# A change to a kernel

A Trainium2 kernel in Tile. Each change is traced through the code before it is run; then its result is given, and at the end why.

## The inputs

From the reference program:

~~~python
kernel_name = 'mk_gnn_preln_d1_gnn_r8_08bc4e'
_drawn_inputs = setup_inputs
def setup_inputs(seed: int=0):
    np.random.seed(seed)
    _w = jnp.asarray
    def _rec_inputs():
        import jax
        import jax.numpy as jnp
        _gk = jax.random.key(seed)
        x = -0.0003713 + 1 * jax.random.normal(jax.random.fold_in(_gk, 1), (12500, 128), jnp.float32)
        _s = jax.random.randint(jax.random.fold_in(_gk, 2), (200000,), 0, 12500, jnp.int32)
        _d = jax.random.randint(jax.random.fold_in(_gk, 3), (200000,), 0, 12500, jnp.int32)
        _loop = jnp.arange(12500, dtype=jnp.int32)
        src = jnp.concatenate([_s, _d, _loop])
        dst = jnp.concatenate([_d, _s, _loop])
        _o = jnp.argsort(dst, stable=True)
        src = src[_o]
        dst = dst[_o]
        edge_attr_48 = -4.21973e-05 + 0.999841 * jax.random.normal(jax.random.fold_in(_gk, 12), (412500, 48), jnp.float32)
        return (x, src, dst, edge_attr_48)
    x, src, dst, edge_attr_48 = _rec_inputs()
    def _L0_gnn_setup():
        import jax, jax.numpy as jnp
        import numpy as np
        N_NODES = 12500
        N_EDGES = 200000
        NODE_DIM = 128
        EDGE_DIM = 48
        GLOBAL_DIM = 64
        N_GRAPHS = 64
        HIDDEN = 256
        key = jax.random.key(seed)
        ks = jax.random.split(key, 9)
        nodes = jax.random.normal(ks[0], (N_NODES, NODE_DIM), dtype=jnp.float32)
        edges = jax.random.normal(ks[1], (N_EDGES, EDGE_DIM), dtype=jnp.float32)
        edge_index = jax.random.randint(ks[2], (2, N_EDGES), 0, N_NODES, dtype=jnp.int64)
        batch = jnp.sort(jax.random.randint(ks[3], (N_NODES,), 0, N_GRAPHS, dtype=jnp.int64))
        graph_globals = jax.random.normal(ks[4], (N_GRAPHS, GLOBAL_DIM), dtype=jnp.float32)
        in_dim = NODE_DIM + EDGE_DIM + GLOBAL_DIM
        s1 = 1.0 / np.sqrt(in_dim)
        s2 = 1.0 / np.sqrt(HIDDEN)
        W1 = jax.random.uniform(ks[5], (in_dim, HIDDEN), minval=-s1, maxval=s1, dtype=jnp.float32)
        b1 = jax.random.uniform(ks[6], (HIDDEN,), minval=-s1, maxval=s1, dtype=jnp.float32)
        W2 = jax.random.uniform(ks[7], (HIDDEN, NODE_DIM), minval=-s2, maxval=s2, dtype=jnp.float32)
        b2 = jax.random.uniform(ks[8], (NODE_DIM,), minval=-s2, maxval=s2, dtype=jnp.float32)
        return {'nodes': nodes, 'edges': edges, 'edge_index': edge_index, 'batch': batch, 'graph_globals': graph_globals, 'W1': W1, 'b1': b1, 'W2': W2, 'b2': b2}
    _L0_gnn_all = _L0_gnn_setup()
    _L0_gnn_in = {k: v for k, v in _L0_gnn_all.items() if k in ('graph_globals', 'W1', 'b1', 'W2', 'b2')}
    del _L0_gnn_all
    return {'x': x, 'src': src, 'dst': dst, 'edge_attr_48': edge_attr_48, 'L0_gnn_graph_globals': _L0_gnn_in['graph_globals'], 'L0_gnn_W1': _L0_gnn_in['W1'], 'L0_gnn_b1': _L0_gnn_in['b1'], 'L0_gnn_W2': _L0_gnn_in['W2'], 'L0_gnn_b2': _L0_gnn_in['b2']}
def setup_inputs(seed=0):
    import zlib
    import numpy as np
    out = dict(_drawn_inputs(seed))
    spreads = {}
    factors = {'L0_gnn_b1': 4.149}
    for name, (base, spread) in spreads.items():
        noise = np.random.default_rng([zlib.crc32(name.encode()), seed]).standard_normal(out[name].shape)
        drawn = base * np.exp(spread * noise) if base else spread * noise
        out[name] = jnp.asarray(drawn.astype(out[name].dtype))
    for name, factor in factors.items():
        out[name] = (out[name] * factor).astype(out[name].dtype)
    return out
~~~

## The kernel

This version passes the check below. Parts that the changes do not touch are left out, as marked.

~~~python
from contextlib import ExitStack
from itertools import groupby
import concourse.bass as bass
import concourse.tile as tile
from concourse import mybir
from concourse.bass import ds
from concourse._compat import with_exitstack
from concourse.masks import make_identity
F32 = mybir.dt.float32
I32 = mybir.dt.int32
AF = mybir.ActivationFunctionType
OP = mybir.AluOpType
# ... lines 13 to 15 left out
P = 128
EPS = 1e-5
T = 6
CE = P * T
CG = 4
GE = CG * CE
GI = 11
IE = GI * GE
IN = 1024
BN = 512
R = 4
ZP = 64
# ... lines 28 to 30 left out
WIN = 186
# ... lines 32 to 35 left out
SLOTS = [(1, 6), (2, 7), (3, 8), (4, 9), (5,), (10, 11)]
NS = len(SLOTS)
HI = 64
# ... lines 39 to 41 left out
    for bank, lo, hi in ((0, 0, BN), (1, BN, 2 * BN), (0, 2 * BN, 3 * BN)):
# ... lines 43 to 46 left out
class Flow:
    def __init__(self, nc, tc):
        self.nc, self.tc = nc, tc
        self.of = {"PE": nc.tensor, "ACT": nc.scalar, "DVE": nc.vector, "POOL": nc.gpsimd, "SP": nc.sync}
        self.seq = []
        self.at = None
    def op(self, eng, name, reads, writes, emit, dma=False, late=None, other=None):
        self.seq.append(dict(eng=eng, name=name, r=tuple(reads), w=tuple(writes), emit=emit, dma=dma, it=self.at, late=late or {}, other=other))
# ... lines 55 to 57 left out
    def order(self, loop):
        lo, hi = loop
        writer, readers, count = {}, {}, {}
        domain = lambda o: "D:" + o["name"] if o["dma"] else o["eng"]
        knows = {e: {} for e in self.of}
        self.body, self.ahead = {}, {e: {} for e in self.of}
        self.first = {}
        for n, o in enumerate(self.seq):
            o["n"] = n
            count[o["name"]] = count.get(o["name"], 0) + 1
            o["count"] = count[o["name"]]
            self.first.setdefault(o["name"], o)
        inside = lambda o: o["it"] is not None and lo <= o["it"] <= hi
        names = {o["name"] for o in self.seq if inside(o)}
        for o in self.seq:
            e, known = o["eng"], knows[o["eng"]]
            def learn(d):
                for k, v in d["knew"].items():
                    known[k] = max(known.get(k, -1), v)
                known[domain(d)] = max(known.get(domain(d), -1), d["n"])
            deps = {}
            for k in o["r"] + o["w"]:
                if k in writer:
                    deps[writer[k]["n"]] = writer[k]
            for k in o["w"]:
                for d in readers.get(k, ()):
                    deps[d["n"]] = d
            o["waits"] = []
            if inside(o):
                for name, back in self.body.get(o["name"], []):
                    for d in self.at_name(name, o["it"] - back):
                        learn(d)
            for n in sorted(deps, reverse=True):
                d = deps[n]
                if known.get(domain(d), -1) >= d["n"]:
                    continue
                if domain(d) == e == domain(o) == "PE":
                    continue
                if not inside(o):
                    o["waits"].append(d)
                elif d["name"] in names:
                    self.body.setdefault(o["name"], []).append((d["name"], o["it"] - d["it"]))
                else:
                    self.ahead[e][d["name"]] = max(self.ahead[e].get(d["name"], 0), d["count"])
                learn(d)
            o["knew"] = dict(known)
# ... lines 104 to 110 left out
        waited |= {n for w in self.body.values() for n, _ in w} | {n for w in self.ahead.values() for n in w}
        made, self.sem, self.rank = {}, {}, {}
        for o in self.seq:
# ... lines 114 to 116 left out
            key = n if n in names or o["dma"] else o["eng"]
            if key not in made:
                made[key] = [self.tc.alloc_semaphore(key.replace(".", "_")), 0]
            self.sem[n] = made[key][0]
            made[key][1] += 1
            self.rank[n, o["count"]] = made[key][1]
        self.extra = {n: 0 for n in waited}
# ... lines 124 to 134 left out
    def unit(self, name):
        return 16 if self.first[name]["dma"] else 1
    def prepare(self, eng):
        for n, k in sorted(self.extra.items()):
            if k and self.first[n]["eng"] == eng:
                self.of[eng].sem_inc(self.sem[n], k * self.unit(n))
    def emit(self, o, waits, i, form=None):
        eng = self.of[o["eng"]]
        late = [(o["late"][n], s, v) for n, s, v in waits if n in o["late"]]
        waits = [(s, v) for n, s, v in waits if n not in o["late"]]
        alone = o["eng"] == "POOL" and not o["dma"]
        for s, v in waits[0 if alone else 1:]:
            eng.wait_ge(s, v)
# ... lines 148 to 152 left out
        if o["name"] in self.sem:
            made[-1].then_inc(self.sem[o["name"]], self.unit(o["name"]))
    def value(self, d):
        return (self.rank[d["name"], d["count"]] + self.extra[d["name"]]) * self.unit(d["name"])
    def straight(self, some):
        for o in some:
            self.emit(o, [(d["name"], self.sem[d["name"]], self.value(d)) for d in o["waits"]], o["it"])
    def run(self):
        lo, hi = self.loop
        nc = self.nc
        start = [o for o in self.seq if o["it"] is None or o["it"] < lo]
        body = [o for o in self.seq if o["it"] == lo]
        end = [o for o in self.seq if o["it"] is not None and o["it"] > hi]
        j = nc.tensor.alloc_register("turn")
        nc.tensor.reg_mov(j, 0)
        for e in self.of:
            self.prepare(e)
        self.straight([o for o in start if o["eng"] != "PE"])
        regs = {}
        for o in body:
            for n, back in self.body.get(o["name"], []):
                u = self.unit(n)
                key = (o["eng"], u, (self.at_lo[n] - lo - back + self.extra[n]) * u)
                if key not in regs:
# ... lines 177 to 185 stand in the diff
                u = self.unit(n)
                waits.append((n, self.sem[n], regs[(o["eng"], u, (self.at_lo[n] - lo - back + self.extra[n]) * u)]))
            self.emit(o, waits, i, form)
        def count(e):
            for (f, u, _), r in regs.items():
                if e == f:
                    self.of[e].reg_add(r, r, u)
        others = [e for e in self.of if e != "PE"]
        for e in others:
            ahead(e)
        until = {o["name"]: o["it"] for o in self.seq if o["it"] is not None and lo <= o["it"] <= hi}
        with nc.Fori(lo, hi + 1, 1, engines=[self.of[e].engine for e in others]) as i:
            for e in others:
                mine = [o for o in body if o["eng"] == e]
                for (until_, other), some in groupby(mine, lambda o: (until[o["name"]], tuple(sorted(o["other"] or {})))):
                    some = list(some)
                    with ExitStack() as last:
                        if other or until_ < hi:
                            last.enter_context(self.of[e].If(i < min(other, default=until_ + 1)))
                        for o in some:
                            repeat(o, i)
                    for k in other:
                        with self.of[e].If(i == k):
                            for o in some:
                                repeat(o, i, k)
                count(e)
        own = [o for o in body if o["eng"] == "PE"]
        pe = nc.tensor
        blocks = {}
        def part(name, over, come=True):
# ... lines 216 to 257 stand in the diff
    N, D = x.shape
    E, DE = edge_attr.shape
    G = graph_globals.shape[1]
    H = W1.shape[1]
    NCH = -(-E // CE)
    NFULL = E // CE
    TAIL = E - NFULL * CE
    TP = TAIL // T
    NB = -(-NCH // P)
    NH = H // P
    WA = 64
    with tc.tile_pool(name="any", bufs=1) as ap, tc.tile_pool(name="ps_any", bufs=1, space=PSUM) as pp:
        ident = ap.tile([P, P], F32, name="g_ident")
# ... lines 271 to 284 left out
        def block(c, rows):
            at = slice(c, c + rows) if isinstance(c, int) else ds(c, rows)
# ... lines 287 to 295 left out
            for t in range(T):
                pt = pp.tile([P, P], F32, name="g_pt")
# ... lines 298 to 303 left out
        full, rows = NFULL - b, NCH - b
# ... lines 305 to 313 left out
        def windows(ev, rv, c):
            lo, hi = [nc.values_load(row[0:1, c], min_val=0, max_val=N - 1,
# ... lines 316 to 319 left out
            with tc.For_i(lo, hi + 1, WA) as at:
                at = nc.s_assert_within(at, 0, N - 1, skip_runtime_bounds_check_because="at most hi")
# ... lines 322 to 338 left out
        w1h = ap.tile([D, H], F32, name="g_w1h")
        w1a = ap.tile([DE, H], F32, name="g_w1a")
        w1u = ap.tile([G, H], F32, name="g_w1u")
        w2 = ap.tile([P, NH, D], F32, name="g_w2")
        b1_sb = ap.tile([P, NH], F32, name="g_b1")
        u = ap.tile([G, 1], F32, name="g_u")
        b2_sb = ap.tile([P, D], F32, name="g_b2")
# ... lines 346 to 358 left out
        def rows_of(v, a, m):
            return (v[a:a + m] if isinstance(a, int) else v[ds(a, m)])
# ... lines 361 to 412 left out
):
    nc = tc.nc
    N, D = x.shape
    E, DE = edge_attr.shape
    G = graph_globals.shape[1]
    H = W1.shape[1]
    NH = H // P
    NIT = E // IE
    NCH = -(-E // CE)
    NFULL = E // CE
    TAIL = E - NFULL * CE
    TP = TAIL // T
    NG = -(-NCH // CG)
    NB = -(-NCH // P)
# ... lines 427 to 436 left out
    const = sbufs.enter_context(tc.tile_pool(name="const", bufs=1))
# ... lines 438 to 440 left out
    S = [bank("s0"), bank("s1")]
    agg = [bank("ax"), bank("ay")]
    pt = bank("pt")
    ph = [bank("ph0"), bank("ph1")]
    po = bank("po")
# ... lines 446 to 449 left out
    off = const.tile([P, (NIT + 1) * GI + 1], F32)
# ... lines 451 to 457 left out
    near, far_ = [[v for v in edge if v[3] == bk] for bk in (1, 0)]
    assert sum(v[2] for v in near) == sum(v[2] for v in far_) == WIN
    pln = const.tile([P, WIN], F32)
    plf = const.tile([P, WIN], F32)
    ssf = const.tile([P, 2, DE], F32)
    ss = [const.tile([P, len(p), DE], F32, name=f"ss{s}") for s, p in enumerate(SLOTS)]
    two = (("a", R), ("b", R))
    xt = [const.tile([P, r, D], F32, name=f"x{k}") for k, r in two]
    xn = [const.tile([P, r, D], F32, name=f"xn{k}") for k, r in two]
    hT = [const.tile([P, r, P], F32, name=f"ht{k}") for k, r in two]
    ag = [const.tile([P, r, n], F32, name=f"ag{k}") for k, r, n in (("s", R, P), ("r", R, RP))]
    hid = [const.tile([P, NH, R, n], F32, name=f"hid{k}") for k, n in (("a", P), ("b", P), ("r", ZP))]
# ... lines 470 to 473 left out
    RD = R * D
    hold = [const.tile([P, (NIT + 2) * RD], F32, name=f"hold{k}") for k in ("a", "b")]
    assert (NB + DF) * CE <= NIT * RD
    ssr = const.tile([P, 2, DE], F32)
    w1h = const.tile([D, H], F32)
    w1a = const.tile([P, H], F32)
    w1u = const.tile([G + 1, H], F32)
    w2 = const.tile([P, NH, D], F32)
    u = const.tile([G + 1, 1], F32)
    b2_sb = const.tile([P, D], F32)
    bias = const.tile([P, NH], F32)
    ident = const.tile([P, P], F32)
# ... lines 486 to 489 left out
    base = const.tile([P, NIT + 1, GI], F32)
    nmod_i = const.tile([P, 1], I32)
    nmod = const.tile([P, 1], F32)
    nofar = const.tile([P, 1], F32)
# ... lines 494 to 500 stand in the diff
    mf = [const.tile([P, P // CG], F32, name=f"mf{k}") for k in range(NB)]
    vv = const.tile([P, NB * P // CG], F32)
    wcol = const.tile([P, 1], F32)
    wmax = const.tile([1, 1], F32)
    f = Flow(nc, tc)
    op = f.op
    A, B, Z = 0, 1, 2
    def dma(eng, name, reads, writes, dst_ap, src_ap, other=None):
        def emit(i):
            with nc.allow_non_contiguous_dma(reason="small pieces"):
                return [f.of[eng].dma_start(dst_ap(i) if callable(dst_ap) else dst_ap, src_ap(i) if callable(src_ap) else src_ap)]
        op(eng, name, reads, writes, emit, dma=True, other=other)
    def load_dst(b, tail=False):
        rows = min(P, NCH - b * P)
        full = min(P, NFULL - b * P)
        d = di[b]
        k = f"di{b}"
        if not tail:
# ... lines 519 to 527 stand in the diff
        for k, g in enumerate(SLOTS[s]):
            if only not in (None, k):
                continue
            dma("SP", f"le{s}.{k}", [], [f"e{s}.{k}"], e[s][:, k * CG:(k + 1) * CG],
                lambda i, g=g: span(edge_attr, i, lambda i: (i + j) % NIT * IE + g * GE, GE).rearrange("(c p t) d -> p c (t d)", p=P, t=T))
    FULL = NFULL - (NIT * GI + 1) * CG
    def load_rest():
        at = (NIT * GI + 1) * GE
        dma("SP", "lez", [], ["e0.0", "e0.1"], e[0][:, :FULL], edge_attr[at:at + FULL * CE].rearrange("(c p t) d -> p c (t d)", p=P, t=T))
# ... lines 537 to 554 stand in the diff
        return rows, min(P // CG, NG - b * P // CG), b * P // CG
    def dst_1(b):
        rows, n, g0 = dst_shape(b)
        d = di[b]
        k = f"di{b}"
        src = [k] + ([k + "r", k + "s"] if b == NB - 1 else [])
        op("DVE", f"fc{b}", src, [f"fc{b}"], lambda i: [nc.vector.tensor_copy(fc[b][:rows], d[:rows, 0:1])])
        k = b % DF
        op("DVE", f"df{b}", src + [f"fc{b}"], [f"df{k}"], lambda i: [
            nc.vector.tensor_scalar(df[k][:rows], d[:rows], fc[b][:rows], (V - 1) / 2, OP.subtract, OP.subtract)])
        op("DVE", f"mf{b}", [f"fc{b}", "m4"], [f"mf{b}"], lambda i: [nc.vector.tensor_scalar(mf[b][:rows], m4[:rows], fc[b][:rows], None, OP.mult)])
    def dst_2(b):
        rows, n, g0 = dst_shape(b)
        ob, ok = agg[0], "of"
        op("PE", f"of{b}", [f"mf{b}", "aq"], [ok], lambda i: [
            nc.tensor.matmul(ob[:, g0:g0 + n], aq[:rows].rearrange("c k n -> c (k n)"), mf[b][:rows, :n], start=True, stop=True, skip_group_check=True)])
        dv = df[b % DF].rearrange("c (p t) -> c t p", t=T)
        rv = rel[:, :, b * P:b * P + rows]
        for t0 in range(0, T, 3):
            key, bk = (("PT", pt), ("PH0", ph[0]), ("PO", po))[(2 * b + t0 // 3) % 3]
            pv = bk[:, :3 * P].rearrange("p (t c) -> p t c", t=3)
            op("PE", f"td{b}.{t0}", [f"df{b % DF}", "ident"], [key],
               lambda i, t0=t0, pv=pv: [nc.tensor.transpose(pv[:, t, :rows], dv[:rows, t0 + t, :], ident[:rows, :rows]) for t in range(3)])
            op("ACT", f"cd{b}.{t0}", [key], [f"rel{b}.{t0}"], lambda i, t0=t0, pv=pv: [nc.scalar.copy(rv[:, t0:t0 + 3], pv[:, :, :rows])])
# ... lines 579 to 587 left out
        op("DVE", "fa", [f"rel{b}.{t0}" for b in range(NB) for t0 in (0, 3)], ["far"], lambda i: [nc.vector.tensor_reduce(
            far, rel[:, :, :NCH], AX.XY, OP.max, apply_absolute_value=True)])
    def verdict_0():
        v0 = NG - 1
        live = NV * (NCH - v0 * CG)
        vs = [f"vv{b}" for b in range(NB)]
        op("DVE", "w0", vs, ["worst1"], lambda i: [nc.vector.tensor_reduce(worst[:, 0:1], vv[:, :v0], AX.X, OP.max, apply_absolute_value=True)])
        op("DVE", "w1", vs, ["worst2"], lambda i: [nc.vector.tensor_reduce(worst[:live, 1:2], vv[:live, v0:NG], AX.X, OP.max, apply_absolute_value=True)])
        f.chain("DVE", "w2", ["worst1", "worst2"], ["worst"],
            lambda: nc.vector.tensor_reduce(worst[:, 2:3], worst[:, 0:2], AX.X, OP.max),
            lambda: nc.vector.tensor_scalar(worst[:, 2:3], worst[:, 2:3], -(WIN - V) / 2, None, OP.add))
    def verdict_1():
        farthest()
        f.chain("DVE", "wc", ["worst", "far"], ["wcol"],
            lambda: nc.vector.tensor_scalar(wcol, far, -(V - 1) / 2, None, OP.add),
            lambda: nc.vector.tensor_tensor(wcol, wcol, worst[:, 2:3], OP.max))
    def verdict_2():
        op("PE", "wt", ["wcol", "ident"], ["PO"], lambda i: [nc.tensor.transpose(po[:1, :P], wcol, ident)])
# ... lines 606 to 608 left out
    def cols(ap, i, a, n):
        return ap[:, ds(a(i), n)] if not isinstance(i, int) else ap[:, a(i):a(i) + n]
    def fetch(j):
        it = (f.at or 0) + j
        g0, g1 = it * GI + 1, min(NG, (it + 1) * GI + 1)
        m = GI * CG
        blocks = [b for b in range(NB) if b * P < g1 * CG and (b + 1) * P > g0 * CG]
        rv = rel_i.rearrange("p g (c t) -> p (g c) t", t=T)
        at = lambda i: ((i + j) * GI + 1) * CG
        op("DVE", "fr", ["relz"] + [f"rel{b}.{t0}" for b in blocks for t0 in (0, 3)], ["rel_i"], lambda i: [nc.vector.tensor_scalar(
            rv, (rel[:, :, at(i):at(i) + m] if isinstance(i, int) else rel[:, :, ds(at(i), m)]).rearrange("p t c -> p c t"),
            0.0, None, OP.add)])
    def fetch_off(j):
        it = (f.at or 0) + j
        g0, g1 = it * GI + 1, min(NG, (it + 1) * GI + 1)
        blocks = [b for b in range(NB) if b * P < g1 * CG and (b + 1) * P > g0 * CG]
        op("DVE", "fo", ["offz"] + [f"off{b}" for b in blocks], ["off_i"], lambda i: [nc.vector.tensor_scalar(
            off_i, cols(off, i, lambda i: (i + j) * GI + 1, GI), 0.0, None, OP.add)])
    def onehot(name, o, reads, r):
        k, n = r.shape[1], r.shape[2]
        ov = o.rearrange("p (k n) v -> p k n v", k=k)
        op("DVE", f"oh{name}", reads + ["iota_v"], [f"oh{name}"], lambda i: [nc.vector.tensor_tensor(
            ov, iota_v[:, None, None, :].to_broadcast([P, k, n, V]), r[:, :, :, None].to_broadcast([P, k, n, V]), OP.is_equal)])
# ... lines 632 to 634 left out
    def onehots(s):
        g = SLOTS[s]
        onehot(s, oh[s], ["rel_i"], rel_i[:, g[0] - 1:g[0]] if len(g) == 1 else rel_i[:, g[0] - 1:g[1]:g[1] - g[0]])
    def split(name, o, some, reads, value):
        emits, c = [], 0
        for j, frm, w, _, _ in some:
            emits.append((c, j, frm, w))
            c += w
        op("DVE", name, reads + ["iota_w"], [name], lambda i: [
            nc.vector.tensor_scalar(o[:, c:c + w], iota_w[:, frm:frm + w], value(j), None, OP.is_equal) for c, j, frm, w in emits])
    def places_near():
        split("pln", pln, near, ["off_i"], lambda j: off_i[:, SLOTS[-1][j] - 1:SLOTS[-1][j]])
    def places_far():
        split("plf", plf, far_, ["off_i"], lambda j: off_i[:, SLOTS[-1][j] - 1:SLOTS[-1][j]])
    def place_ends(sides):
        todo = []
        for side in sides:
            sv, pv, some = ((ss[5], pln, near), (ssf, plf, far_))[side]
# ... lines 653 to 656 left out
        todo.sort(key=lambda v: (v[0], 1 - v[1]))
# ... lines 658 to 664 left out
    def places(s):
        windows(s, pl[s], ["off_i"], [off_i[:, v - 1:v] for v in SLOTS[s]])
# ... lines 667 to 675 left out
    def sums(s):
        m = len(SLOTS[s])
        add_up(s, s % 2, oh[s], e[s], ss[s], [f"e{s}.{j}" for j in range(m)], m * CG)
    def place(s, fresh=(), part=None):
        groups, sv, pv = SLOTS[s], ss[s], pl[s]
        todo = [(n, j) + v for j, g in enumerate(groups) for n, v in enumerate(pieces(g)) if part is None or v[0] == part]
        todo.sort(key=lambda v: v[2] if len(groups) == 1 else (v[0] if v[1] == 0 else 1 - v[0], v[1]))
# ... lines 683 to 693 left out
    def stats(k):
        op("DVE", f"st{k}", [f"x{k}"], [f"st{k}"], lambda i: [nc.vector.bn_stats(st[:, k * R + r], xt[k][:, r]) for r in range(R)])
    def variance():
        s, v = sm, st
        op("DVE", "sm0", [f"st{k}" for k in (A, B)], ["sma"], lambda i: [
            nc.vector.tensor_tensor(s[:, 0:2], v[:, :, 1:3].rearrange("p r c -> p c r"), v[:, :, 4:6].rearrange("p r c -> p c r"), OP.add)])
        op("DVE", "sm1", [f"st{k}" for k in (A, B)], ["smb"], lambda i: [
            nc.vector.tensor_tensor(s[:, 2], v[:, :, 1], v[:, :, 4], OP.subtract)])
        f.chain("DVE", "sm2", ["sma"], ["smb"],
            lambda: nc.vector.tensor_tensor(s[:, 2], s[:, 2], s[:, 2], OP.mult),
            lambda: nc.vector.scalar_tensor_tensor(s[:, 3], s[:, 2], D / 4.0, s[:, 1], OP.mult, OP.add))
    def root():
        op("ACT", "sq", ["smb", "eps"], ["sc"], lambda i: [nc.scalar.activation(sc, sm[:, 3], AF.Sqrt, bias=eps, scale=1.0 / D)])
    def shift():
        f.chain("DVE", "sh", ["sma"], ["sc", "sh"],
            lambda: nc.vector.reciprocal(sc, sc),
            lambda: nc.vector.scalar_tensor_tensor(sh, sm[:, 0], -0.5, sc, OP.mult, OP.mult))
    def norm(k, some=range(R)):
        c = k * R
        for r in some:
# ... lines 714 to 729 stand in the diff
        op(eng, f"ag{k}", [f"bk{k % 2}"], [f"ag{k}"], lambda i: [
            copy(ag[k // 2][h:h + DE], agg[k % 2][h:h + DE, :n * R].rearrange("p (c r) -> p r c", r=R))])
    def layer_x(name, key, o, k, a, first=True):
        src = hT[A][:, :, Z0:ZP] if k == Z else hT[k]
        op("PE", f"hh{name}", [f"hT{k % 2}", "w1h"], [key], lambda i: [
            nc.tensor.matmul(o, w1h[:, a * P:(a + 1) * P], src, start=first, stop=False, skip_group_check=True)])
    def layer_e(name, key, o, k, a):
        h = HI * (k % 2)
        op("PE", f"ha{name}", [f"ag{k}", "w1a", "w1b"], [key], lambda i: [
            nc.tensor.matmul(o, w1a[h:h + DE, a * P:(a + 1) * P], ag[k // 2][h:h + DE], start=False, stop=True, skip_group_check=True)])
    def relu(name, key, o, k, a):
        h = hid[k][:, a, :, Z0:] if k == Z else hid[k][:, a]
        op("ACT", f"hi{name}", [key, "bias"] + ["hidz"] * (k == Z), [f"hid{k}.{a}"], lambda i: [
            nc.scalar.activation(h, o, AF.Relu, bias=bias[:, a:a + 1])])
    middle = [(a, k) + v for a, bs in ((1, (("PT", pt), ("PO", po))), (0, (("PH0", ph[0]), ("PH1", ph[1])))) for k, v in enumerate(bs)]
    def layers(fn, some=range(2 * NH)):
        for n in some:
            a, k, key, bk = middle[n]
# ... lines 748 to 756 stand in the diff
        n = P // ZP
        for h in range(R // n):
# ... lines 759 to 789 stand in the diff
            out=ident, in_=ident, compare_op=OP.not_equal, fill=1.0, base=0, pattern=[[-1, P]], channel_multiplier=1), ["ident"])
        pool("s5z", ["ssf"], lambda: nc.gpsimd.memset(ssf[:, 0], 0.0))
        pool("io0", ["nmod_i"], lambda: nc.gpsimd.iota(nmod_i, pattern=[[0, 1]], base=0, channel_multiplier=1))
        pool("io1", ["iota_v"], lambda: nc.gpsimd.iota(iota_v, pattern=[[2, V]], base=1 - V, channel_multiplier=0, allow_small_or_imprecise_dtypes=True))
        pool("io2", ["base"], lambda: nc.gpsimd.iota(base, pattern=[[IN, NIT + 1], [GSTEP, GI]], base=(WIN - V) // 2 - BACK, channel_multiplier=0,
                                                     allow_small_or_imprecise_dtypes=True))
        pool("io3", ["iota_w"], lambda: nc.gpsimd.iota(iota_w, pattern=[[1, WIN]], base=0, channel_multiplier=0, allow_small_or_imprecise_dtypes=True))
        pool("offz", ["offz"], lambda: nc.gpsimd.memset(off[:, NG:], 0.0))
        dma("POOL", "lw1u", [], ["w1u"], w1u[:G], W1[D + DE:D + DE + G])
# ... lines 799 to 809 stand in the diff
            lambda: nc.vector.tensor_copy(nmod, nmod_i),
            lambda: nc.vector.tensor_scalar(nofar, nmod, float(V), 4096.0, OP.is_ge, OP.mult),
            lambda: nc.vector.tensor_tensor(nmod, nmod, nofar, OP.add))
        op("DVE", "m4", ["ident"], ["m4"], lambda i: [nc.vector.tensor_reduce(m4, ident.rearrange("c (g k) -> c g k", k=CG), AX.X, OP.add)])
        f.chain("DVE", "aq", ["ident"], ["a4", "aq"],
# ... lines 815 to 959 stand in the diff
        for a in range(NH):
            layer_e(f"z{a}", "S0", zr[a], Z, a)
        for a in range(NH):
            relu(f"z{a}", "S0", zr[a], Z, a)
        verdict_2()
        second(B, ph[1], "PH1", -1)
        store("sob", B, NIT - 1, "ACT")
        second_z(pt, "PT")
        store_z("SP")
        for e_ in f.of:
            op(e_, f"rb{e_}", ["bad"], [], lambda i, e_=e_: [f.of[e_].reg_load(flag_of[f.of[e_].engine], bad[0:1, 0:1])])
# ... lines 971 to 973 left out
    for it in range(NIT):
        body(it)
    epilogue()
# ... lines 977 to 983 stand in the diff
        f.run()
    isbad = nc.snap(flags, min_val=0, max_val=1)
    sbufs.close()
    with tc.If(isbad >= 1, label="skip"):
        general(tc, x, dst, edge_attr, graph_globals, W1, b1, W2, b2, out)
_INS = ["x", "dst", "edge_attr_48", "L0_gnn_graph_globals", "L0_gnn_W1", "L0_gnn_b1", "L0_gnn_W2", "L0_gnn_b2"]
# ... lines 990 to 1010 left out
~~~

## The check

Each version is built for the chip and then run in the instruction-level simulator with its race detector on. The run must end, and the outputs must be finite and agree with the reference within bounds. A version can fail by a data race, a semaphore race, a deadlock, NaN or inf, wrong values, a read of memory that it has not written, or a refusal by the build. The simulator fills memory that was never written with NaN and refuses most reads of bytes that still belong to an earlier tile. Tile gives a tile its slot at its first write; tiles of one tag take their slots in the order in which the code first writes them, while other ready work may be reordered; a deadlock over slots is found when the kernel is built. The race detector takes semaphore waits and drains, with what follows from them, as order. Queue order serves between TensorE's matmuls and transposes, except in the row-tile case below; on another engine it does not order a compute instruction's write after an earlier compute instruction's read, whatever the distance. It also counts as data races, when nothing orders them, two engines on one PSUM bank and 32-partition quadrant, reads included; two matmuls from different row tiles of one tiling mode into one bank and quadrant; and two Pool instructions in which different Q7 cores both read or both write the same 16 partitions, the cores being counted from each operand's start partition. A wait on an engine's compute instruction covers its earlier compute instructions. Most reads of SBUF or PSUM bytes last written under another tensor's name are refused, padding included.

## Change 1, to the kernel above

~~~diff
--- before.py
+++ after.py
@@ -177,9 +177,10 @@
                     r = self.of[o["eng"]].alloc_register(f"w_{o['eng']}_{len(regs)}")
                     self.of[o["eng"]].reg_mov(r, key[2] + lo * u)
                     regs[key] = r
-        def ahead(e):
+        def ahead(e, late=False):
             for n, c in sorted(self.ahead[e].items()):
-                self.of[e].wait_ge(self.sem[n], (self.rank[n, c] + self.extra[n]) * self.unit(n))
+                if (e == "PE" and n in self.weights) == late:
+                    self.of[e].wait_ge(self.sem[n], (self.rank[n, c] + self.extra[n]) * self.unit(n))
         def repeat(o, i, form=None):
             waits = []
             for n, back in self.body.get(o["name"], []):
@@ -216,42 +217,77 @@
             if come:
                 pe.br("pe_" + name)
             blocks[name] = nc.switch_bb("pe_" + name, parent=blocks[over]) if over else nc.switch_bb("pe_" + name)
-        stop = self.stop
+        def either(under, yes, no):
+            pe.br_lt(j, under, on_true="pe_" + yes, on_false="pe_" + no)
+        cut = [o["name"] for o in own].index(self.mark)
         todo = [o for o in start if o["eng"] == "PE"]
-        turn = [o["name"] for o in own].index(self.turn)
         half = [o["name"] for o in todo].index(self.half)
+        n = 4
+        turns = hi - lo + 1
         part("head", None)
         pe.reg_add(j, j, 1)
-        pe.br_cmp(j, 5, "pe_second", "pe_early", "IS_GE")
+        pe.br_cmp(j, n + 1, "pe_second", "pe_early", "IS_GE")
         part("second", "head", False)
-        for o in own[turn:]:
+        for o in own[cut:]:
             repeat(o, None)
         count("PE")
         pe.br("pe_gate")
         part("early", "head", False)
-        pe.br_cmp(j, 2, "pe_early1", "pe_touch", "IS_GE")
+        either(2, "early3", "early1")
         part("early1", "early", False)
-        pe.br_lt(j, 3, on_true="pe_work0", on_false="pe_early2")
+        either(3, "work0", "early2")
         part("work0", "early1", False)
         self.straight(todo[:half])
-        pe.br("pe_head")
+        pe.br("pe_early3")
         part("early2", "early1", False)
-        pe.br_lt(j, 4, on_true="pe_at_stop", on_false="pe_work1")
+        either(4, "work1", "early3")
         part("work1", "early2", False)
         self.straight(todo[half:])
         ahead("PE")
+        pe.br("pe_early3")
+        part("early3", "early", False)
+        either(2, "head", "early4")
+        part("early4", "early3", False)
         pe.br("pe_gate")
-        part("touch", "early", False)
+        part("gate", "head", False)
+        either(n, "at_stop", "gate1")
+        part("gate1", "gate", False)
+        either(n + turns, "first", "after")
+        part("first", "gate1", False)
+        at = "first"
+        for name, some in groupby(own[:cut], lambda o: o["name"]):
+            some = list(some)
+            if name == self.stop:
+                part("at_stop", "gate")
+                either(3, "head", "at_stop1")
+                part("at_stop1", "at_stop", False)
+                either(n, "if_" + self.brief[0], "go")
+                part("go", "at_stop1", False)
+                at = "go"
+            if name not in self.brief:
+                for o in some:
+                    repeat(o, None)
+                continue
+            first = name == self.brief[0]
+            part("if_" + name, "at_stop1" if first else at)
+            either(n + 1, "brief_" + name, "whole_" + name)
+            at = "if_" + name
+            part("brief_" + name, at, False)
+            if first:
+                either(n, "head", "brief")
+                part("brief", "brief_" + name, False)
+                ahead("PE", True)
+            for o in some:
+                if o["name"] in self.sem:
+                    pe.sem_inc(self.sem[o["name"]], 1)
+            pe.br("pe_both_" + name)
+            part("whole_" + name, at, False)
+            for o in some:
+                repeat(o, None)
+            part("both_" + name, at)
+            at = "both_" + name
         pe.br("pe_head")
-        part("gate", "head", False)
-        for o in own[:turn]:
-            if o["name"] == stop:
-                part("at_stop", "head")
-                pe.br_lt(j, 4, on_true="pe_head", on_false="pe_go")
-                part("go", "at_stop", False)
-            repeat(o, None)
-        pe.br_lt(j, hi - lo + 4, on_true="pe_head", on_false="pe_after")
-        part("after", "go", False)
+        part("after", "gate1", False)
         self.straight(end)
 def general(tc, x, dst, edge_attr, graph_globals, W1, b1, W2, b2, out):
     nc = tc.nc
@@ -494,7 +530,7 @@
     m4 = const.tile([P, P // CG], F32)
     a4 = const.tile([P, CG], F32)
     aq = const.tile([P, CG, NV], F32)
-    spare = hold[0][:, RD:]
+    spare = hold[0][:, 2 * RD:]
     di = [spare[:, b * CE:(b + 1) * CE].bitcast(I32) for b in range(NB)]
     df = [spare[:, (NB + k) * CE:(NB + k + 1) * CE] for k in range(DF)]
     fc = [const.tile([P, 1], F32, name=f"fc{k}") for k in range(NB)]
@@ -519,9 +555,9 @@
             dma("SP", f"ld{b}", [], [k], d[:full], dst[b * P * CE:(b * P + full) * CE].rearrange("(c e) -> c e", e=CE))
         elif full < rows:
             n = CE // TAIL
-            dma("ACT", f"ld{b}r", [], [k + "r"], d[full:rows, :n * TAIL].rearrange("a (n e) -> a n e", e=TAIL),
+            dma("SP", f"ld{b}r", [], [k + "r"], d[full:rows, :n * TAIL].rearrange("a (n e) -> a n e", e=TAIL),
                 dst[None, None, E - TAIL:E].to_broadcast([1, n, TAIL]))
-            dma("ACT", f"ld{b}s", [], [k + "s"], d[full:rows, n * TAIL:], dst[None, E - TAIL:E - TAIL + CE - n * TAIL])
+            dma("SP", f"ld{b}s", [], [k + "s"], d[full:rows, n * TAIL:], dst[None, E - TAIL:E - TAIL + CE - n * TAIL])
     def span(ap, i, a, n):
         return ap[ds(a(i), n)] if not isinstance(i, int) else ap[a(i):a(i) + n]
     def load_e(s, j, only=None):
@@ -537,18 +573,18 @@
         dma("SP", "lezt", [], ["e0.1", "ezt"], e[0][:TP, FULL], edge_attr[E - TAIL:E].rearrange("(p t) d -> p (t d)", t=T))
     def rows_of(ap, i, a, m, r):
         return span(ap, i, a, m * r).rearrange("(p r) d -> p (r d)", r=r)
-    def load_x(k, n):
+    def load_x(k, n, eng="ACT"):
         rest = lambda i: [nc.scalar.dma_start(xt[A][:ZP].rearrange("p r d -> p (r d)"), x[N - ZP * R:].rearrange("(p r) d -> p (r d)", r=R))]
         none = lambda i: [nc.scalar.nop(nofuse=True)]
-        dma("ACT", f"lx{k}", [], [f"x{k}"], xt[k].rearrange("p r d -> p (r d)"),
+        dma(eng, f"lx{k}", [], [f"x{k}"], xt[k].rearrange("p r d -> p (r d)"),
             lambda i: rows_of(x, i, lambda i: (i + n) % NIT * IN + k * BN, P, R), other={NIT - n: rest if k == A else none})
     def store(name, k, j, eng="SP"):
-        dma(eng, name, [f"hold{k}.{j}"], [], rows_of(out, j, lambda j: j * IN + k * BN, P, R), hold[k][:, j * RD:(j + 1) * RD])
+        dma(eng, name, [f"hold{k}.{j}"], [], rows_of(out, j, lambda j: j * IN + k * BN, P, R), hold[k][:, (j + 1) * RD:(j + 2) * RD])
     def store_z(eng):
         q = Z0 + RP - RP % 16
         for tag, lo, hi in (("", Z0, q), ("t", q, ZP)):
             dma(eng, "soz" + tag, [f"hold{A}.{NIT}"], [], out[N - (ZP - lo) * R:N - (ZP - hi) * R].rearrange("(p r) d -> p (r d)", r=R),
-                hold[A][lo:hi, NIT * RD:(NIT + 1) * RD])
+                hold[A][lo:hi, (NIT + 1) * RD:])
     flat = base.rearrange("p i g -> p (i g)")
     def dst_shape(b):
         rows = min(P, NCH - b * P)
@@ -714,16 +750,14 @@
             op("ACT", f"xn{k}.{r}", [f"x{k}", "sc", "sh"], [f"xn{k}"], lambda i, r=r: [
                 nc.scalar.activation(xn[k][:, r], xt[k][:, r], AF.Relu, bias=sh[:, c + r:c + r + 1], scale=sc[:, c + r:c + r + 1])])
     def held(k, i, j):
-        return cols(hold[k], i, lambda i: (i + j) * RD, RD).rearrange("p (r d) -> p r d", r=R)
+        return cols(hold[k], i, lambda i: (i + 1 + j) * RD, RD).rearrange("p (r d) -> p r d", r=R)
     def add_b(k, n):
         op("POOL", f"xb{k}", [f"x{k}", "b2"] + (["spare"] if k == A and f.at + n > 0 else []), [f"hold{k}.{f.at + n}"], lambda i: [
             nc.gpsimd.tensor_tensor(held(k, i, n), xt[k], b2_sb[:, None, :].to_broadcast([P, R, D]), OP.add)])
-    def turn(k):
-        pv = S[k].rearrange("p (r c) -> p r c", r=R)
-        op("PE", f"tu{k}", [f"xn{k}", "ident"], [f"S{k}"], lambda i: [nc.tensor.transpose(pv[:, r], xn[k][:, r], ident) for r in range(R)])
-    def turned(k):
-        pv = S[k].rearrange("p (r c) -> p r c", r=R)
-        op("ACT", f"hT{k}", [f"S{k}"], [f"hT{k}"], lambda i: [nc.scalar.copy(hT[k], pv)])
+    def turn(k, bk, key):
+        pv = bk.rearrange("p (r c) -> p r c", r=R)
+        op("PE", f"tu{k}", [f"xn{k}", "ident"], [key], lambda i: [nc.tensor.transpose(pv[:, r], xn[k][:, r], ident) for r in range(R)])
+        op("ACT", f"hT{k}", [key], [f"hT{k}"], lambda i: [nc.scalar.copy(hT[k], pv)])
     def sums_out(k, eng="ACT"):
         h, n = HI * (k % 2), RP if k == Z else P
         copy = nc.scalar.copy if eng == "ACT" else nc.vector.tensor_copy
@@ -748,9 +782,8 @@
             fn(f"{k}.{a}", key, bk.rearrange("p (r c) -> p r c", r=R), k, a)
     def second(k, bk, key, j):
         ov = bk.rearrange("p (r d) -> p r d", r=R)
-        for a in reversed(range(NH)):
-            op("PE", f"w2{k}.{a}", [f"hid{k}.{a}", "w2"], [key], lambda i, a=a: [
-                nc.tensor.matmul(ov[:, r], hid[k][:, a, r], w2[:, a], start=(a == NH - 1 and r == 0), stop=True, skip_group_check=True) for r in range(R)])
+        op("PE", f"w2{k}", [f"hid{k}.{a}" for a in range(NH)] + ["w2"], [key], lambda i: [
+            nc.tensor.matmul(ov[:, r], hid[k][:, a, r], w2[:, a], start=(a == 0), stop=(a == NH - 1)) for r in range(R) for a in range(NH)])
         op("DVE", f"ho{k}", [key] + (["spare"] if k == A else []), [f"hold{k}.{f.at + j}"], lambda i: [
             nc.vector.tensor_tensor(held(k, i, j), ov, held(k, i, j), OP.add)])
     def second_z(bk, key):
@@ -759,31 +792,30 @@
             op("PE", f"w2{Z}.{h}", [f"hid{Z}.{a}" for a in range(NH)] + ["w2"], [key], lambda i, h=h: [
                 nc.tensor.matmul(bk[:, h * D:(h + 1) * D], hid[Z][:, a, h * n:(h + 1) * n], w2[:, a], start=(a == 0), stop=(a == NH - 1))
                 for a in range(NH)])
-        rows = hold[A][:ZP, NIT * RD:(NIT + 1) * RD].rearrange("p (h s d) -> p s h d", s=n, d=D)
+        rows = hold[A][:ZP, (NIT + 1) * RD:].rearrange("p (h s d) -> p s h d", s=n, d=D)
         op("DVE", f"ho{Z}", [key], [f"hold{A}.{NIT}"], lambda i: [
             nc.vector.tensor_tensor(rows[:, s], bk[s * ZP:(s + 1) * ZP, :R // n * D].rearrange("p (h d) -> p h d", d=D), rows[:, s], OP.add)
             for s in range(n)])
     def prologue():
         f.at = -1
+        for b in range(NB):
+            load_dst(b)
+            load_dst(b, True)
+        dma("SP", "le5.1", [], ["e5.1"], e[5][:, CG:], edge_attr[:GE].rearrange("(c p t) d -> p c (t d)", p=P, t=T))
+        load_e(0, 1, 0)
         for k in (A, B):
-            load_x(k, 1)
-        for b in range(NB - 1):
-            load_dst(b)
-        load_dst(NB - 1, True)
-        dma("ACT", "lw1h", [], ["w1h"], w1h, W1[0:D])
-        dma("ACT", "lw1a", [], ["w1a"], w1a[0:DE], W1[D:D + DE])
-        dma("ACT", "lw1b", [], ["w1b"], w1a[HI:HI + DE], W1[D:D + DE])
-        dma("ACT", "lw2", [], ["w2"], w2, W2.rearrange("(a p) d -> p a d", p=P))
-        dma("ACT", "lb2", [], ["b2"], b2_sb, b2[None, :].to_broadcast([P, D]))
-        dma("SP", "le5.1", [], ["e5.1"], e[5][:, CG:], edge_attr[:GE].rearrange("(c p t) d -> p c (t d)", p=P, t=T))
-        for s in range(NS):
+            load_x(k, 1, "SP")
+        load_e(0, 1, 1)
+        dma("SP", "lw1h", [], ["w1h"], w1h, W1[0:D])
+        dma("SP", "lb2", [], ["b2"], b2_sb, b2[None, :].to_broadcast([P, D]))
+        for s in range(1, NS):
             for k in (0, 1):
-                if (s, k) == (5, 1):
-                    continue
-                if k < len(SLOTS[s]):
+                if (s, k) != (5, 1) and k < len(SLOTS[s]):
                     load_e(s, 1, k)
-            if s == 0:
-                load_dst(NB - 1)
+            if s == 1:
+                dma("SP", "lw1a", [], ["w1a"], w1a[0:DE], W1[D:D + DE])
+                dma("SP", "lw1b", [], ["w1b"], w1a[HI:HI + DE], W1[D:D + DE])
+                dma("SP", "lw2", [], ["w2"], w2, W2.rearrange("(a p) d -> p a d", p=P))
         pool = lambda name, w, fn, r=(): op("POOL", name, r, w, lambda i: [fn()])
         pool("id0", ["ident"], lambda: nc.gpsimd.memset(ident, 0.0))
         pool("id1", ["ident"], lambda: nc.gpsimd.affine_select(
@@ -799,11 +831,14 @@
         dma("POOL", "lu", [], ["u"], u[:G], graph_globals[0:1].rearrange("a g -> g a"))
         dma("POOL", "lb1", [], ["b1"], w1u[G:], b1[None, :])
         pool("relz", ["relz"], lambda: nc.gpsimd.memset(rel[:, :, NCH:], 0.0))
+        pool("holdz", ["hold0.-1"], lambda: nc.gpsimd.memset(hold[0][:, :RD], 0.0))
+        pool("holdy", ["hold1.-1"], lambda: nc.gpsimd.memset(hold[1][:, :RD], 0.0))
         pool("hidz", ["hidz"], lambda: nc.gpsimd.memset(hid[Z][:, :, :, :Z0], 0.0))
         op("DVE", "c0", [], ["eps", "zero", "worst1", "worst2"], lambda i: [
             nc.vector.memset(zero, 0.0), nc.vector.memset(eps, EPS), nc.vector.memset(worst, 0.0)])
         op("DVE", "u1", [], ["u1"], lambda i: [nc.vector.memset(u[G:], 1.0)])
-        op("DVE", "sz", [], ["bk1"], lambda i: [nc.vector.memset(agg[1][:, :DE], 0.0)])
+        op("DVE", "sz", [], ["bk1", "S0", "S1", "PH0"], lambda i: [
+            nc.vector.memset(v, 0.0) for v in (agg[1][:, :DE], S[0][:, :2 * DE], S[1], ph[0][:, 3 * P:])])
         op("ACT", "c1", ["eps"], ["sc"], lambda i: [nc.scalar.activation(sc[:, 0:1], eps, AF.Sqrt, bias=eps)])
         f.chain("DVE", "nm", [], ["nmod_i", "nmod"],
             lambda: nc.vector.tensor_scalar(nmod_i, nmod_i, NV - 1, None, OP.bitwise_and),
@@ -815,145 +850,120 @@
             lambda: nc.vector.tensor_reduce(a4, ident.rearrange("c (g k) -> c k g", k=CG), AX.X, OP.add),
             lambda: nc.vector.tensor_copy(aq, a4[:, :, None].to_broadcast([P, CG, NV])))
         op("DVE", "c3", ["iota_v"], ["iota_v"], lambda i: [nc.vector.tensor_scalar(iota_v, iota_v, 0.5, None, OP.mult)])
-        dst_1(0)
-        dst_2(0)
-        stats(A)
-        stats(B)
-        variance()
-        root()
-        dst_1(1)
-        shift()
-        norm(A)
-        add_b(A, 1)
-        add_b(B, 1)
-        dst_2(1)
-        fetch(1)
+        for b in range(NB):
+            dst_1(b)
+            dst_2(b)
         onehot(5, oh[5][:, q:], ["rel0.0", "rel0.3"], rel[:, :, :CG].rearrange("p t c -> p c t"))
         op("PE", "su5", ["oh5", "e5.1"], ["bk1"], lambda i: [
             nc.tensor.matmul(agg[1][NV * c:NV * c + V, :DE], oh[5][:, (CG + c) * T + t], e[5][:, CG + c, t * DE:(t + 1) * DE],
                              start=(t == 0), stop=(t == T - 1), skip_group_check=True)
             for t in range(T) for c in range(CG)])
         load_e(5, 1, 1)
-        norm(B)
+        op("ACT", "ssf", ["bk1"], ["ssf", "bk1"], lambda i: [nc.scalar.copy(ssf[:, 1], agg[1][:, :DE])])
+        fetch(1)
         onehots(0)
-        turn(A)
-        turned(A)
-        dst_1(2)
-        dst_2(2)
-        turn(B)
-        turned(B)
-        load_x_next(2)
-        dst_1(3)
-        dst_2(3)
-        dst_1(4)
-        dst_2(4)
-        onehots(1)
         op("PE", "bi", ["w1u", "u", "u1", "b1"], ["of"], lambda i: [
             nc.tensor.matmul(agg[0][:, NG + a:NG + a + 1], w1u[:, a * P:(a + 1) * P], u, start=True, stop=True, skip_group_check=True) for a in range(NH)])
-        layers(layer_x, (0, 1))
-        op("ACT", "ssf", ["bk1"], ["ssf", "bk1"], lambda i: [nc.scalar.copy(ssf[:, 1], agg[1][:, :DE])])
-        onehots(2)
-        onehots(3)
-        onehots(4)
-        onehots(5)
         stats(A)
         stats(B)
         variance()
+        root()
+        onehots(1)
+        shift()
+        norm(A)
+        norm(B)
+        add_b(A, 1)
+        add_b(B, 1)
+        onehots(2)
         dst_3("of", range(NB))
         op("DVE", "bj", ["of"], ["bias"], lambda i: [nc.vector.tensor_scalar(bias, agg[0][:, NG:NG + NH], 0.0, None, OP.add)])
         op("DVE", "spare", [], ["spare", "bk0"] + [f"di{b}" for b in range(NB)] + [f"di{NB - 1}r", f"di{NB - 1}s"] + [f"df{k}" for k in range(DF)],
            lambda i: [nc.vector.memset(spare[:, 0:1], 0.0)])
-        split("plf", plf, far_, ["off0"], lambda j: off[:, 0:1])
+        for s in (3, 4, 5):
+            onehots(s)
         fetch_off(1)
         for s in range(NS - 1):
             places(s)
         places_near()
+        split("plf", plf, far_, ["off0"], lambda j: off[:, 0:1])
     def load_x_next(n):
         for k in (A, B):
             load_x(k, n)
     def body(it):
         f.at = it
-        def add_slots(s):
-            sums(s)
-            if it < NIT - 1:
-                load_e(s, 1)
-        more = it < NIT - 1
+        def add_slots(*some):
+            for s in some:
+                sums(s)
+                if it < NIT - 1:
+                    load_e(s, 1)
         fetch(1)
         add_slots(0)
+        load_x_next(1)
         onehots(0)
-        add_slots(1)
-        add_slots(2)
+        add_slots(1, 2)
+        onehots(1)
+        turn(A, pt, "PT")
+        second(A, ph[0], "PH0", -1)
+        turn(B, po, "PO")
+        onehots(2)
+        layers(layer_x)
+        stats(A)
+        stats(B)
+        variance()
         root()
-        shift()
-        onehots(1)
-        add_slots(3)
-        norm(A, (0,))
-        add_slots(4)
-        norm(A, (1,))
-        add_slots(5)
-        norm(A, (2, 3))
-        norm(B, (0,))
         add_b(A, 1)
         add_b(B, 1)
-        if more:
-            for s in (2, 3, 4, 5):
-                onehots(s)
+        shift()
+        norm(A, (0,))
+        add_slots(3)
+        norm(A, (1,))
+        onehots(3)
+        add_slots(4)
+        norm(A, (2,))
+        onehots(4)
+        add_slots(5)
+        norm(A, (3,))
+        norm(B, (0, 1))
+        onehots(5)
         place(0, (0, 1))
         for s in (1, 2, 3, 4):
             place(s)
         place_ends((0, 1))
         sums_out(A)
         sums_out(B)
-        norm(B, (1, 2, 3))
-        if more:
-            load_x_next(2)
-        layers(layer_x, (2, 3))
+        second(B, S[1], "S1", -1)
         layers(layer_e)
-        layers(relu, (0, 2, 1, 3))
-        if more:
-            turn(A)
-            turn(B)
-            turned(A)
-            turned(B)
         keep_ends()
         places_far()
         fetch_off(1)
-        places(0)
-        places(1)
-        if more:
-            for s in (2, 3, 4):
-                places(s)
-            places_near()
-            second(A, ph[0], "PH0", 0)
-            second(B, ph[1], "PH1", 0)
-            layers(layer_x, (0, 1))
-            stats(A)
-            stats(B)
-            variance()
+        layers(relu)
+        norm(B, (2, 3))
+        for s in (0, 1, 2, 3, 4):
+            places(s)
+        places_near()
     def epilogue():
         f.at = NIT
         load_rest()
         for j in range(NIT - 1):
             for k in (A, B):
                 store("soh", k, j)
-        verdict_0()
-        verdict_1()
-        turn(A)
-        turned(A)
+        turn(A, S[0], "S0")
         rest = lambda j, c: P if j * CG + c < FULL else TP
         op("PE", "sur", ["oh0", "oh1", "e0.0", "e0.1", "ezt"], ["S1"], lambda i: [
             nc.tensor.matmul(S[1][NV * c:NV * c + V, j * DE:(j + 1) * DE], oh[j][:rest(j, c), c * T + t], e[0][:rest(j, c), j * CG + c, t * DE:(t + 1) * DE],
                              start=(t == 0), stop=(t == T - 1), skip_group_check=True)
             for j, t, c in [(j, t, c) for j in range(2) for t in range(T) for c in range(CG) if j * CG + c < RC]])
-        op("DVE", "ssr", ["S1"], ["ssr"], lambda i: [nc.vector.tensor_copy(ssr.rearrange("p j d -> p (j d)"), S[1][:, :2 * DE])])
+        op("ACT", "ssr", ["S1"], ["ssr"], lambda i: [nc.scalar.copy(ssr.rearrange("p j d -> p (j d)"), S[1][:, :2 * DE])])
         place_ends((1,))
+        verdict_0()
+        verdict_1()
         second(A, ph[0], "PH0", -1)
         store("soa", A, NIT - 1)
         todo = [(j,) + v for j, g in enumerate((1, 2)) for v in pieces(g)]
         op("PE", "pcr", ["ssr", "pl0", "pl1"], ["bk0"], lambda i: [
             nc.tensor.matmul(agg[bk][:DE, at:at + w], ssr[:, j], pl[j][:, 0, frm:frm + w], start=False, stop=True, skip_group_check=True)
             for j, bk, at, frm, w in todo])
-        sums_out(Z, "DVE")
+        sums_out(Z)
         zr = [S[0][:, a * RN:(a + 1) * RN].rearrange("p (r c) -> p r c", r=R) for a in range(NH)]
         for a in range(NH):
             layer_x(f"z{a}", "S0", zr[a], Z, a, a == 0)
@@ -977,7 +987,8 @@
     f.at = NIT + 1
     ends = [f"x{k}" for k in (A, B)] + [f"hold{k}.{j}" for k in (A, B) for j in range(NIT + 1)]
     op("SP", "end", [], ends, lambda i: [nc.sync.nop(nofuse=True)])
-    f.stop, f.turn, f.half = "su3", "tu0", "of1"
+    f.mark, f.half, f.stop = "ha0.1", "of2", "su2"
+    f.brief, f.weights = ("w20", "w21"), ("lw1h", "lw1a", "lw1b", "lw2")
     f.order((0, NIT - 1))
     tc.mark_branch_hint_location("skip", engines=[ET.PE, ET.DVE])
     with tc.tile_critical(no_gpsimd_drain=True):
~~~

### Trace

1. The hunks in order.
- `ahead` gains `late`: TensorE waits on `lw1h, lw1a, lw1b, lw2` move to a later call.
- TensorE branch program rewritten: register `j`, `n = 4`, `turns`, `brief_`/`whole_` blocks, a new `pe.sem_inc` on the `w20`/`w21` semaphores.
- `spare` moves to `2 * RD`.
- Tail `dst` loads move from ACT to SP.
- `load_x` gains `eng`; `store` and `store_z` shift by RD.
- `held` shifts by RD; `turn` takes a bank and includes the `hT` copy.
- `second` becomes one op per k, r outer, `start=(a == 0)`.
- `second_z` rows shift; prologue loads reordered, weights on SP.
- New memsets `holdz`, `holdy`; `sz` also zeroes S1 and parts of S0 and ph0.
- Prologue, body and epilogue reordered; `second` in the body uses j = -1, banks ph0 and S1; `turn` uses pt and po.
- `mark="ha0.1"`, `half="of2"`, `stop="su2"`.

2. Numbers. IE = 11·4·768 = 33792, NIT = 412500 // 33792 = 12, NCH = 538, NFULL = 537, TAIL = 84, NB = 5, NG = 135, RD = 512, turns = 12.

3. Does `hold` fit? It has 14·RD columns. `held(k, i, j)` starts at (i+1+j)·RD: i=0, j=-1 gives slot 0; i=11, n=1 gives slot 13, the last. `spare` is now 12·RD long, which is the bound of `assert (NB + DF) * CE <= NIT * RD`. Prologue `add_b(k, 1)` has `it = -1` and writes slot 1, outside `spare`. `store` reads slot j+1 for key `hold.j`, matching `held`; `store_z` reads slot 13. Indices agree.

4. TensorE program by hand.
- j=1: early, early3, head.
- j=2: early1, work0, early3, early4, gate (2<4), at_stop (2<3), head.
- j=3: early2, work1 with `ahead("PE")`, gate, at_stop, at_stop1 (3<4), if_w20, brief_w20 (3<4), head.
- j=4: early2, early3, gate, gate1, first; ops to su2; at_stop, go; if_w20 (4<5), brief with the late waits and `sem_inc`; brief_w21; head.
- j=5: second half of iteration 0, `count`, gate1 (5<16), first half of iteration 1 with whole blocks.
- j=16: second half of iteration 11, then `after`.

First halves run for j=4..15 and second halves for j=5..16, twelve each. No path loops for ever.

5. Are the weights ordered? Body TensorE order is su0, su1, su2, tu0, w20, tu1, hh, su3.., places, w21, ha. The late waits sit at w20 in iteration 0, before `hh` (w1h), `ha` (w1a) and any whole `w2`. Of the weights, prologue `bi` reads only `w1u`, loaded on POOL. A deadlock needs those SP loads to depend on later TensorE work: the SP loads before them have no compute dependency, and `load_e(5, 1, 1)`, which waits on `su5`, comes after `lw2`. Closed.

6. Iteration 0 skips the w2 matmuls, yet `ho0` and `ho1` run. Are their inputs written? `ho0` reads all of ph0 and slot 0 of hold[0]. ph0 columns 0..383 come from `td` with index (2b + t0//3) % 3 = 1: b=0 (t0=3) and b=2 (t0=0), both 128 rows; `sz` writes columns 384 on. `holdz` writes slot 0. `ho1` reads S1, fully zeroed by `sz`, and `holdy`. Slot 0 is never stored. `sz` declares PH0, and `td0.3` comes after it through `of0`'s wait on `mf0`, a later DVE operation.

7. Is `ho0` in iteration 0 ordered against ph0's prologue accessors? `order` records w20's dependencies on `td2.0`/`cd2.0` as learned or in `ahead["PE"]`, which runs at j=3. `ho0` waits only on the w20 semaphore. That count now comes from `pe.sem_inc`, which is attached to no matmul. The Trainium skill, "PSUM — Partial Sum Buffer", warns that a sequencer-side increment fires on dispatch and not on completion. So this increment does not by itself prove `td2.0` finished. Another chain does: `fetch(1)` and `farthest`-independent DVE work read `rel`; prologue `onehot(5)` and `fetch(1)` on DVE read `rel0.*` after `cd0.*`, but that covers only block 0 (chunks 4..47). For block 2, DVE `dst_3` and `bj` read "of"; the first of them waits on `bi`, a TensorE instruction issued after every `td`, which covers them. ACT's `cd2.0` read is covered because DVE `shift` waits on `root`, later on ACT. Both precede `ho0` on DVE.

8. The same question for w21, bank S1. In iteration 0 the last real accessors before `ho1` are `su5` (TensorE writes, bank s % 2 = 1) and ACT's `ss5` copy. In `order`, w21 writes S1, so it depends on the `ss5` reader, unless TensorE already knows it: `place_ends` reads `ss[5]` and waits on it before. `ho1` learns w21's knowledge and waits only on w21's semaphore. In brief form, the increment follows TensorE waits already passed in its stream, including that on `ss5`, itself after `su5`. The wait belongs to the `place_ends` matmuls; a doubt is whether it holds `sem_inc` back too. Independently, DVE before `ho1` in iteration 0 has `onehots(5)`, which writes `oh5` and waits on `su5`'s read, covering TensorE's S1 writes. No DVE wait covers ACT's `ss5`: DVE's last wait on ACT is `shift` on `root`, earlier than `ss5`. `emit` sends `waits[1:]` as `wait_ge` and the first wait through lines left out, so whether it blocks the sequencer is not shown.

9. Consequence. If the detector credits the increment with the earlier TensorE waits, `ho1` is ordered after `ss5`; if not, ACT and DVE read S1 in one quadrant unordered, which counts as a race. After `ho1`, iteration 1's `su1` waits on `ho1` as a reader.

10. Brief w20 drops no body wait: `su2`'s wait on `ss0` already covers PH0's prior accessors with back = 1. `hh0.0` writes PH0 next and waits on `ho0` itself. Semaphore counts stay one per iteration, so `ho0` sees 1 and w20's next increment follows `hh0.0`, which waited on `ho0`. The w21 count is likewise held by `su1`.

11. Accumulation in `second`. Each r is a closed group, a=0 with start, a=1 without. A later start clears the bank's bits but not finished data. `turn` into pt and po is copied by `hT` before `hh` overwrites: `hh0.1` writes PT and reads hT0; `hh1.1` likewise. `hh` groups in pt, po, ph0, ph1 stay open until `ha`, and w21 uses S1, so nothing clears them.

12. xn for iteration it is made in it-1: `norm(B, (2, 3))` is ACT's last work in the body, and `tu1` follows next trip. `load_x_next(1)` at trip i loads block i+1 and waits on earlier readers of `x`. `hid` from trip i-1 is read by w20 and w21 before `layers(relu)` rewrites it. The `other` form at NIT-1 = 11 lies inside the loop. Epilogue `second(…, -1)` handles block 11; `soh` stores blocks 0..10, finished by trip 11.

13. Epilogue `ssr` on ACT reads S1 after `sur`, which waits on `ho1`. `plf` is still written before trip 0's `place_ends`. The bodies of `add_up`, `dst_3` and `keep_ends` are left out.

14. Weighing. Indices, branch counts and first writes close. The riskiest access is `ho1` reading S1 in iteration 0 behind `pe.sem_inc`; it is closed if `place_ends`' wait on `ss5` precedes the increment in TensorE's stream as order. No fault is certain from the printed lines; a pass is forecast, with a PSUM race as the alternative.

Verdict before the run: it passes the check (chance of passing: 57 in 100).

### Result

The version failed with a data race.

~~~text
RaceCondition: Single-core race (core 0)
WRITE(oh2_88) without proper synchronization with prior op READ(oh2_88) which is PE instruction #158, but this WRITE is only synchronized with PE instructions through #157.
Prior Instruction I-633 :  PE Matmult wait:S[ss0]>=R[PE_w_PE_0] out=[dt.float32@s0_65_set:[[512, 28], [1, 48]]] in=[dt.float32@e2_76_set:[[2560, 128], [1, 48]], dt.float32@oh2_88_set:[[1344, 128], [1, 28]]] start_tensor_calc=True stop_tensor_calc=False tile_size=(128, 32) tile_position=(0, 0) 
Current Instruction I-379 : DVE TensorTensor out=[dt.float32@oh2_88_set:[[1344, 128], [1, 1344]]] in=[dt.float32@iota_v_132_set:[[28, 128], [0, 2], [0, 24], [1, 28]], dt.float32@rel_i_84_set+48:[[264, 128], [120, 2], [1, 24], [0, 28]]] op=AluOpType.is_equal  update:S[oh2]++1
~~~

## Trying a fix

The message says the DVE write of `oh2` (I-379, `onehots(2)`) is ordered only after PE #157, while #158, the first `su2` matmul (out `s0_65`), reads `oh2`. The body traces `su2`, `tu0`, `w20`, `ho0`, then `oh2`. `ho0` waits on `w20`, and `learn` credits DVE with all TensorE work up to it, so `oh2` gets no wait on `su2`. A whole `w20` makes that true. In iteration 0 the change's `brief_w20` block runs a bare `pe.sem_inc`, which can rise while `su2` is still running. `brief_w21` has the same slip: `plf` and the `pl` tiles are rewritten after `ho1`. One repair is to put completed TensorE work before each brief increment. A wait in the brief block mends every reader.

~~~diff
--- before.py
+++ after.py
@@ -278,4 +278,6 @@
                 part("brief", "brief_" + name, False)
                 ahead("PE", True)
+            done = [o for o in own if o["n"] < some[0]["n"] and o["name"] in self.sem][-1]
+            pe.wait_ge(self.sem[done["name"]], self.value(done))
             for o in some:
                 if o["name"] in self.sem:
~~~

Before each brief increment TensorE now waits for its last signalled instruction of iteration 0: `tu0`, awaited by `hT0`, and likely the last placement, awaited by `ag0` or `ag1`. Completion covers `su2` and, through the placement's waits, `ss5`. The brief block runs only at j=4, so the constant count fits, and nothing waited on needs a later TensorE operation. The left-out semaphore counts and a second fault hidden behind this one are the risks. Chance of passing: 77 in 100.

The patched version passed the check.

The run confirms that a TensorE wait before each brief increment removes the reported race, and no further fault showed; the patched version was not run on a chip. It cures the fault and keeps the skipped `w2` matmuls. It gives up TensorE's queueing past `tu0` and past the last signalled operation before `w21` in trip 0. That this one is a placement is guessed from left-out lines. The two waits were not tested apart.

## Why change 1 failed

The rule that decides the case comes from the Trainium skill, "PSUM — Partial Sum Buffer": semaphore operations run on the sequencer, which waits for earlier instructions to be dispatched, not completed. In the earlier kernel the same `learn` was safe because TensorE's loop increments came from `then_inc` on matmuls.

A chip is likely exposed too: the `su2` matmuls can be dispatched and still running while DVE writes the next trip's one-hots, giving wrong sums (not run).

The trace in hindsight. Step 7 had the mechanism, "this increment does not by itself prove `td2.0` finished", but steps 7, 8 and 10 applied it only to the banks that `ho0` and `ho1` read. No step listed the waits that `learn` prunes afterwards. The printed body has `second(A, ph[0], "PH0", -1)`, `turn(B, po, "PO")`, `onehots(2)`, so the next DVE operation after `ho0` is such a case. Step 14's "No fault is certain from the printed lines" was false.

Step 6 missed a `ph[0]` writer: b=3, t0=3 gives 7 % 3 = 1. The cover in step 7 still holds, with `cd3.3` before `root`.

Step 8's suspicion, `ho1` against `ss5`, is not the reported fault. In the patched version the wait before `w21`'s brief increment likely orders that pair too, through the last placement.

To carry over. When a change replaces a matmul's attached increment with a bare `sem_inc` on some trip, and a helper prunes waits by what a wait implies, list every later wait that the waiting engine drops on the strength of that semaphore. Check each dropped pair for that trip, not only the direct waiter's operands.
